# Twelve mean-aggregation graph steps with an MLP, then two graph-convolution layers

A Trainium2 kernel in raw Bass, and a series of changes to it. Each change is traced through the code, then its result is given.

The kernel builds a dense 3125 by 3125 fp16 adjacency matrix `adj` in SBUF by multiplying one-hot matrices for windows of five destination nodes, and a flag selects a general construction when the windows do not cover every edge. Each of twelve steps splits `state` into `hi` and `lo` fp16 parts, sums them over edges on the tensor engine, scales the sums to means, applies a two-layer MLP with GELU and tanh, and updates `state` in place for seven groups of up to four node tiles. Afterwards the input is added, rows are normalised, and two graph-convolution layers reuse the same PSUM banks and staging buffers. Five engines run separate instruction streams, and named semaphores with counts such as `t * NG + g + 1` order every hand-over between them.

## The inputs

The reference program's inputs, by name, type and shape:

~~~text
x: float32 [3125, 128]
src: int32 [53125]
dst: int32 [53125]
L0_gnn_W_in: float32 [128, 128]
L0_gnn_b_in: float32 [128]
L0_gnn_W1: float32 [128, 256]
L0_gnn_b1: float32 [256]
L0_gnn_W2: float32 [256, 128]
L0_gnn_b2: float32 [128]
L0_gnn_clearance: float32 [1]
L1_gnn_W1: float32 [128, 128]
L1_gnn_b1: float32 [128]
L1_gnn_W2: float32 [128, 128]
L1_gnn_b2: float32 [128]
~~~

## The kernel

This version passes the check below. Parts that the changes do not touch are left out, as marked.

~~~python
from contextlib import ExitStack
import concourse.bass as bass
from concourse import mybir
F32 = mybir.dt.float32
F16 = mybir.dt.float16
I32 = mybir.dt.int32
ALU = mybir.AluOpType
ACT = mybir.ActivationFunctionType
AX = mybir.AxisListType
NODES = 3125
P = 125
TILES = NODES // P
EDGES = 53125
FEAT = 128
HID = 256
STEPS = 12
DT = 0.5
EPS = 1e-5
GROUP_TILES = 4
GROUPS = [(g * GROUP_TILES, min(GROUP_TILES, TILES - g * GROUP_TILES)) for g in range(7)]
NG = len(GROUPS)
TAIL = NG - 1
WIN = 5
WINDOWS = NODES // WIN
WCOLS = WINDOWS // P
SLOTS = 128
CHUNK = EDGES // P
BANK_WIN = 4
BATCH = 3 * BANK_WIN
BATCHES = WINDOWS // BATCH
BLOCK = NODES // 5
HALVES = [(0, 313), (313, BLOCK - 313)]
SUB = 5
TURNS = CHUNK // SUB
SPLIT_TOP = 14
LN_SCALE = 2.0**11
def gnn_kernel(nc, x, src, dst, W_in, b_in, W1, b1, W2, b2, clearance, G1, gb1, G2, gb2, out):
    ctx = ExitStack()
    with ctx:
        def sb(name, shape, dt):
            return ctx.enter_context(nc.sbuf_tensor(name, shape, dt))
        def sem(name):
            return ctx.enter_context(nc.semaphore(name))
        rdeg_dram = nc.dram_tensor("rdeg_scratch", (NODES,), F32).ap()
        dinv_dram = nc.dram_tensor("dinv_scratch", (NODES,), F32).ap()
        deg_dram = nc.dram_tensor("deg_scratch", (NODES,), F32).ap()
        x2_dram = nc.dram_tensor("x2_scratch", (NODES, FEAT), F32).ap()
        rest_dram = nc.dram_tensor("rest_scratch", (TILES, P, NODES), F16).ap()
        adj_flat = sb("adj", [P, TILES * NODES + 1], F16)
        adj = adj_flat[:, 0:TILES * NODES].rearrange("p (k d) -> p k d", k=TILES)
        state = sb("state", [P, TILES, FEAT], F32)
        hi = sb("hi", [P, TILES, FEAT], F16)
        lo = sb("lo", [P, TILES, FEAT], F16)
        w_in = sb("w_in", [FEAT, FEAT], F32)
        w1 = sb("w1", [FEAT, HID], F32)
        w2 = sb("w2", [FEAT, 2, FEAT], F32)
        wg = sb("wg", [FEAT, 2, FEAT], F32)
        bias = sb("bias", [P, 4, FEAT], F32)
        b1c = sb("b1c", [FEAT, 2], F32)
        ident = sb("ident", [P, P], F32)
        rest_tile = sb("rest_tile", [P, GROUP_TILES * P], F16)
        cols = sb("cols", [128, 296], F32)
        flag = sb("flag", [1, 1], I32)
        scratch = sb("scratch", [128, 5587], F32)
        at = [0]
        def col(n):
            at[0] += n
            return cols[:, at[0] - n:at[0]]
        decay = col(1)
        keep = col(1)
        bound = col(STEPS + 1)
        pow2 = col(STEPS + 1)
        scale = col(STEPS + 1)
        unscale = col(STEPS + 1)
        now_unscale = col(1)
        next_scale = col(1)
        top = col(4)
        mean_var = col(TILES * 2)
        ln_a = col(TILES)
        ln_b = col(TILES)
        dinv_col = col(TILES)
        part_max = col(8)
        deg = col(TILES)
        rdeg = col(TILES)
        root = col(TILES)
        dinv = col(TILES)
        assert at[0] <= 296
        row = scratch[:, 0:NODES]
        xload = scratch[0:P, 0:TILES * FEAT].rearrange("p (k f) -> p k f", f=FEAT)
        o = TILES * FEAT
        agg = [scratch[:, o:o + 500], scratch[:, o + 500:o + 625]]
        o += 625
        hid = [scratch[:, o:o + 1000].rearrange("p (h n) -> p h n", h=2),
# ... lines 94 to 139 left out
        def place(n, like=room):
            o[0] += n
            return like[:, o[0] - n:o[0]]
# ... lines 143 to 169 left out
        total = place(1)
        assert o[0] <= TILES * NODES // 2
        ps = ctx.enter_context(nc.psum_tensor("ps", [128, 8, 512], F32))
        ps_agg = [ps[:, 0, :], ps[:, 1, :], ps[:, 2, :]]
        ps_hid = [ps[:, 3, :], ps[:, 4, :]]
        ps_out = [ps[:, 5, :], ps[:, 6, :]]
        s_x = [sem(f"x_loaded{g}") for g in range(NG)]
        s_w = sem("weights_loaded")
        s_first = sem("chunk_firsts_loaded")
        s_const = sem("constants_made")
        s_below = sem("compares_made")
        s_chunk = sem("chunks_counted")
        s_chunk_i = sem("chunk_numbers_ready")
# ... lines 183 to 203 left out
        s_v = sem("vector_chain")
        s_kc = sem("window_keys_copied")
        s_tab = sem("scale_tables_ready")
        s_lr = [sem(f"one_hots_ready{u}") for u in range(2)]
        s_mm = [sem(f"windows_multiplied{u}") for u in range(2)]
        s_ev = [sem(f"windows_stored{u}") for u in range(2)]
        s_last = [sem(f"last_window_{n}") for n in ("one_hots", "multiplied", "stored")]
        s_now = sem("step_scales_ready")
        s_hi = sem("hi_ready")
        s_lo = sem("lo_ready")
        s_agg = sem("sums_over_edges_ready")
        s_aggT = sem("means_ready")
        s_hid = sem("hidden_products_ready")
        s_gelu = sem("gelu_ready")
# ... lines 218 to 224 left out
        g_count = sem("general_count_made")
        g_conv = sem("general_chain")
        g_ready = sem("general_one_hots_ready")
        g_done = sem("general_turn_multiplied")
        g_tile = sem("general_tile_summed")
        g_restk = sem("general_rest_kept")
        g_kept = sem("general_tile_kept")
        g_store = sem("general_rest_stored")
        g_degk = sem("general_degrees_kept")
        g_degs = sem("general_degrees_stored")
        g_degl = sem("general_degrees_loaded")
        s_xr = [sem(f"x_reloaded{g}") for g in range(NG)]
        s_x2 = sem("x2_ready")
        s_x2v = sem("x2_variances_ready")
        s_x2s = sem("x2_deviations_ready")
        s_x2o = sem("x2_stored")
        s_x2i = sem("x2_reloaded")
        s_dinv = sem("dinv_row_loaded")
# ... lines 243 to 253 left out
        block = ctx.enter_context(nc.Block())
        x_v = x.rearrange("(k p) f -> p k f", p=P)
        out_v = out.rearrange("(k p) f -> p k f", p=P)
        x2_v = x2_dram.rearrange("(k p) f -> p k f", p=P)
        def tiles_of(t, g):
            k0, nt = GROUPS[g]
            return t[:, k0:k0 + nt, :].rearrange("p k f -> p (k f)")
        def window_layout(a):
            return a.rearrange("(g q d) -> q g d", g=WCOLS, q=P)
        @block.sync
        def _(sp):
            with nc.allow_non_contiguous_dma("125 single integers"):
                sp.dma_start(first_i, dst.rearrange("(p c) -> p c", c=CHUNK)[:, 0:1]).then_inc(s_first, 16)
            for g in range(NG):
                k0, nt = GROUPS[g]
                sp.dma_start(state[:, k0:k0 + nt, :], x_v[:, k0:k0 + nt, :]).then_inc(s_x[g], 16)
            sp.dma_start(w_in[:, :], W_in).then_inc(s_w, 16)
            sp.dma_start(w1[:, :], W1).then_inc(s_w, 16)
            sp.dma_start(w2[:, :, :], W2.rearrange("(h p) f -> p h f", p=FEAT)).then_inc(s_w, 16)
            sp.dma_start(wg[:, 0, :], G1).then_inc(s_w, 16)
            sp.dma_start(wg[:, 1, :], G2).then_inc(s_w, 16)
            for i, b in enumerate((b_in, b2, gb1, gb2)):
                sp.dma_start(bias[:, i, :], b.rearrange("(a f) -> a f", a=1).broadcast_to((P, FEAT))
                             ).then_inc(s_w, 16)
            with nc.allow_non_contiguous_dma("a bias of 256 as two columns"):
                sp.dma_start(b1c[:, :], b1.rearrange("(h p) -> p h", p=FEAT)).then_inc(s_w, 16)
            with nc.allow_non_contiguous_dma("one float on every partition"):
                sp.dma_start(decay, clearance.rearrange("(a f) -> a f", a=1).broadcast_to((128, 1))
                             ).then_inc(s_w, 16)
            sp.wait_ge(s_flag, 1)
            missed = sp.value_load(flag[0:1, 0:1], min_val=0, max_val=1)
            with sp.If(missed != 0):
                sp.wait_ge(s_last[2], 1)
                sp.dma_start(e_raw.bitcast(I32), dst.rearrange("(p c) -> p c", c=CHUNK)).then_inc(g_in, 16)
                sp.dma_start(e_sk.bitcast(I32), src.rearrange("(p c) -> p c", c=CHUNK)).then_inc(g_in, 16)
                with sp.Fori(0, 5) as j:
                    with sp.Fori(0, TILES) as k:
                        sp.wait_ge(g_kept, j * TILES + k + 1)
                        sp.dma_start(rest_dram[bass.ds(k, 1), :, bass.ds(j * BLOCK, BLOCK)].rearrange("k p d -> p (k d)"),
                                     g_rest).then_inc(g_store, 16)
                    sp.wait_ge(g_degk, j + 1)
                    sp.dma_start(deg_dram[bass.ds(j * BLOCK, BLOCK)].rearrange("(a n) -> a n", a=1),
                                 g_deg).then_inc(g_degs, 16)
                sp.wait_ge(g_store, 16 * 5 * TILES)
                sp.wait_ge(g_degs, 16 * 5)
                sp.dma_start(deg[0:P, :].rearrange("p (g d) -> p g d", g=WCOLS), window_layout(deg_dram)
                             ).then_inc(g_degl, 16)
# ... lines 301 to 311 left out
            def stream_rest(turn, g):
                k0, nt = GROUPS[g]
                with sp.Fori(0, TILES) as k:
                    sp.wait_ge(s_restu, (turn * NG + g) * TILES + k)
                    sp.dma_start(rest_tile[:, 0:nt * P],
                                 rest_dram[bass.ds(k, 1), :, k0 * P:(k0 + nt) * P].rearrange("k p d -> p (k d)")
                                 ).then_inc(s_rest[g], 16)
            with sp.If(missed != 0):
                with sp.Fori(0, STEPS) as t:
                    for g in range(NG):
                        stream_rest(t, g)
            sp.wait_ge(s_aggT, NG * STEPS)
            for g in range(NG):
                k0, nt = GROUPS[g]
                sp.dma_start(xload[:, k0:k0 + nt, :], x_v[:, k0:k0 + nt, :]).then_inc(s_xr[g], 16)
            sp.wait_ge(s_x2, NG)
            sp.dma_start(row, dinv_dram.rearrange("(a n) -> a n", a=1).broadcast_to((128, NODES))
                         ).then_inc(s_dinv, 16)
            sp.dma_start(x2_v, state[:, :, :]).then_inc(s_x2o, 16)
            with sp.If(missed != 0):
                for g in range(NG):
                    stream_rest(STEPS, g)
            sp.wait_ge(s_x2o, 16)
            sp.wait_ge(c_lo[1], NG)
            sp.dma_start(state[:, :, :], x2_v).then_inc(s_x2i, 16)
            with sp.If(missed != 0):
                for g in range(NG):
                    stream_rest(STEPS + 1, g)
            for g in range(NG):
                k0, nt = GROUPS[g]
                sp.wait_ge(c_use[1], g + 1)
                sp.dma_start(out_v[:, k0:k0 + nt, :], state[:, k0:k0 + nt, :]).then_inc(s_res, 16)
            sp.wait_ge(s_res, 16 * NG)
        @block.gpsimd
        def _(pool):
            big = dict(allow_small_or_imprecise_dtypes=True)
            nc.gpsimd.iota(thresholds, pattern=[[WIN, WINDOWS]], base=0, channel_multiplier=0, **big)
            nc.gpsimd.iota(wbase, pattern=[[P * WIN, WCOLS]], base=0, channel_multiplier=WIN, **big)
            nc.gpsimd.memset(ones_f, 1.0)
            nc.gpsimd.memset(ones16, 1.0).then_inc(s_const, 1)
            nc.gpsimd.memset(ident[:, :], 0.0).then_inc(s_const, 1)
            pool.wait_ge(s_const, 2)
            nc.gpsimd.affine_select(out=ident[:, :], in_=ident[:, :], compare_op=ALU.not_equal, fill=1.0,
                                    base=0, pattern=[[-1, P]], channel_multiplier=1)
            nc.gpsimd.iota(count12, pattern=[[1, 128], [0, BATCH]], base=0, channel_multiplier=0, **big
                           ).then_inc(s_const, 1)
            pool.wait_ge(s_chunk_i, 1)
            for g in range(WCOLS):
                nc.gpsimd.indirect_dma_start(
                    rows_i[:, g, :], None, dst.rearrange("(n o) -> n o", o=1),
                    bass.IndirectOffsetOnAxis(ap=chunk_i[:, g:g + 1], axis=0)).then_inc(s_rows[g], 16)
            pool.wait_ge(s_start, 1)
            for g in range(WCOLS):
                for rows, edges in ((wdst_i, dst), (wsrc_i, src)):
                    nc.gpsimd.indirect_dma_start(
                        rows[:, g, :], None, edges.rearrange("(n o) -> n o", o=1),
                        bass.IndirectOffsetOnAxis(ap=start_i[:, g:g + 1], axis=0)).then_inc(s_wedges, 16)
            pool.wait_ge(s_flag, 1)
            missed = pool.value_load(flag[0:1, 0:1], min_val=0, max_val=1)
            with pool.If(missed != 0):
                pool.wait_ge(s_last[2], 1)
                nc.gpsimd.iota(c625, pattern=[[1, BLOCK]], base=0, channel_multiplier=0, **big).then_inc(g_count, 1)
        @block.tensor
        def _(pe):
# ... lines 376 to 380 left out
            def entry_transpose(g):
                k0, nt = GROUPS[g]
                pe.wait_ge(s_y, g + 1)
                if g >= 2:
                    pe.wait_ge(s_yTc, g - 1)
                for i in range(nt):
                    mm = nc.tensor.transpose(ps[:, g % 2, i * P:(i + 1) * P], state[:, k0 + i, :], ident[:, :])
                mm.then_inc(s_yT, 1)
            def entry_product(g):
                k0, nt = GROUPS[g]
                pe.wait_ge(s_yTc, g + 1)
                if g >= 2:
                    pe.wait_ge(s_et, g - 1)
                for i in range(nt):
                    mm = nc.tensor.matmul(ps[0:P, 2 + g % 2, i * FEAT:(i + 1) * FEAT],
                                          yT[g % 2][:, i * P:(i + 1) * P], w_in[:, :], start=True, stop=True)
                mm.then_inc(s_e, 1)
            pe.wait_ge(s_const, 3)
            pe.wait_ge(s_w, 16 * 11)
            entry_transpose(0)
            for g in range(NG):
# ... lines 402 to 412 left out
            mm.then_inc(s_keysT, 1)
            pe.wait_ge(s_kc, 1)
            def window(buf, w, bank, place):
                target = bank[:, 0:TILES * BANK_WIN * WIN].rearrange("p (k c) -> p k c", k=TILES)
                return nc.tensor.matmul(target[:, :, place * WIN:(place + 1) * WIN], Lb[buf][:, :, w],
                                        Rb[buf][:, :, w].rearrange("p (k d) -> p k d", d=WIN),
                                        start=True, stop=True)
# ... lines 420 to 429 left out
            with pe.If(missed != 0):
                pe.wait_ge(s_last[2], 1)
                pe.wait_ge(g_conv, 1)
                def tile_sum(j, number, left):
                    first = (j * (TILES + 1) + number) * TURNS
                    pe.wait_ge(g_ready, first + 1)
# ... lines 436 to 475 left out
            with pe.Fori(0, STEPS) as t:
                def hidden(g):
                    n = GROUPS[g][1] * P
                    pe.wait_ge(s_aggT, t * NG + g + 1)
                    pe.wait_ge(s_gelu, t * 2 * NG + 2 * g)
                    for h in range(2):
                        nc.tensor.matmul(ps_hid[h][:, 0:n], w1[:, h * FEAT:(h + 1) * FEAT],
                                         agg[g == TAIL][:, 0:n], start=True, stop=True).then_inc(s_hid, 1)
                def outputs(g):
                    nt = GROUPS[g][1]
                    pe.wait_ge(s_gelu, t * 2 * NG + 2 * g + 2)
                    pe.wait_ge(s_tanh, t * NG + (g if g < TAIL else 0))
                    for i in range(nt):
                        for h in range(2):
                            mm = nc.tensor.matmul(ps_out[g == TAIL][0:P, i * FEAT:(i + 1) * FEAT],
                                                  hid[g == TAIL][:, h, i * P:(i + 1) * P], w2[:, h, :],
                                                  start=(h == 0), stop=(h == 1))
                    mm.then_inc(s_out, 1)
                for g in range(NG):
                    pe.wait_ge(s_aggT, t * NG + max(g - 1, 0))
                    edge_sums(t, g, s_lo, t * NG).then_inc(s_agg, 1)
                    if g >= 2:
                        outputs(g - 2)
# ... lines 499 to 505 left out
                def product(g):
                    nt = GROUPS[g][1]
                    pe.wait_ge(c_aggT[layer], g + 1)
                    if 0 < g < TAIL:
                        pe.wait_ge(c_use[layer], g)
                    for i in range(nt):
                        mm = nc.tensor.matmul(ps_out[g == TAIL][0:P, i * FEAT:(i + 1) * FEAT],
                                              agg[g == TAIL][:, i * P:(i + 1) * P], wg[:, layer, :],
                                              start=True, stop=True)
                    mm.then_inc(c_out[layer], 1)
# ... lines 516 to 529 left out
        def _(act):
            def split_hi(group, state_count, factor):
                act.wait_ge(s_upd, state_count)
                nc.scalar.activation(tiles_of(hi, group), tiles_of(state, group), ACT.Copy, scale=factor
                                     ).then_inc(s_hi, 1)
            act.wait_ge(s_var, 1)
            nc.scalar.activation(ln_a[0:P, :], ln_b[0:P, :], ACT.Sqrt).then_inc(s_std, 1)
            act.wait_ge(s_tab, 1)
            for g in range(NG):
                n = GROUPS[g][1] * FEAT
                act.wait_ge(s_eb, g + 1)
                if g >= 2:
                    act.wait_ge(s_upd, g - 1)
                nc.scalar.activation(etanh[g % 2][:, 0:n], ps[0:P, 2 + g % 2, 0:n], ACT.Tanh).then_inc(s_et, 1)
                if g >= 1:
                    split_hi(g - 1, g, scale[0:P, 0:1])
            split_hi(TAIL, NG, scale[0:P, 0:1])
            with act.Fori(0, BATCHES // 2) as i:
                for u in range(2):
                    act.wait_ge(s_mm[u], i + 1)
                    act.wait_ge(s_kc, 1)
                    nc.scalar.activation(
                        adj[:, :, bass.ds((i * 2 + u) * BATCH * WIN, BATCH * WIN)].rearrange(
                            "p k (b c) -> p b k c", b=3),
                        ps[0:P, 3 * u:3 * u + 3, 0:TILES * BANK_WIN * WIN].rearrange(
                            "p b (k c) -> p b k c", k=TILES), ACT.Copy).then_inc(s_ev[u], 1)
            act.wait_ge(s_last[1], 1)
            nc.scalar.activation(
                adj[:, :, NODES - WIN:NODES],
                ps[0:P, 6, 0:TILES * BANK_WIN * WIN].rearrange("p (k c) -> p k c", k=TILES)[:, :, 0:WIN],
                ACT.Copy).then_inc(s_last[2], 1)
            act.wait_ge(s_deg1, 1)
            nc.scalar.activation(root[0:P, :], root[0:P, :], ACT.Sqrt).then_inc(s_sqrt, 1)
            with act.Fori(0, STEPS) as t:
                def gelu(g):
                    n = GROUPS[g][1] * P
                    act.wait_ge(s_out, t * NG + (g if g < TAIL else 0))
                    for h in range(2):
                        act.wait_ge(s_hid, t * 2 * NG + 2 * g + h + 1)
                        nc.scalar.activation(hid[g == TAIL][:, h, 0:n], ps_hid[h][:, 0:n], ACT.Gelu,
                                             bias=b1c[:, h:h + 1], scale=now_unscale
                                             ).then_inc(s_gelu, 1)
                def tanh(g):
                    n = GROUPS[g][1] * FEAT
                    act.wait_ge(s_bias, t * NG + g + 1)
                    act.wait_ge(s_upd, (t + 1) * NG + g)
                    nc.scalar.activation(act_out[:, 0:n], ps_out[g == TAIL][0:P, 0:n], ACT.Tanh
                                         ).then_inc(s_tanh, 1)
                def next_hi(g):
                    split_hi(g, (t + 1) * NG + g + 1, next_scale[0:P, :])
                act.wait_ge(s_now, t + 1)
                for g in range(1, NG):
                    if g >= 2:
                        tanh(g - 2)
                    gelu(g - 1)
                gelu(TAIL)
                act.wait_ge(s_agg, (t + 1) * NG)
                for g in range(3):
                    next_hi(g)
# ... lines 589 to 592 left out
                for g in range(TAIL - 1, NG):
                    next_hi(g)
            act.wait_ge(s_x2v, 1)
            nc.scalar.activation(ln_a[0:P, :], ln_b[0:P, :], ACT.Sqrt).then_inc(s_x2s, 1)
            act.wait_ge(s_top, 1)
            act.wait_ge(c_agg[0], NG)
            for g in range(NG):
                nc.scalar.activation(tiles_of(hi, g), tiles_of(state, g), ACT.Copy, scale=top[0:P, 2:3]
                                     ).then_inc(c_hi, 1)
        @block.vector
        def _(dve):
            chain = [0]
            def link(ins):
                chain[0] += 1
                ins.then_inc(s_v, 1)
                dve.wait_ge(s_v, chain[0])
            V = nc.vector
            dve.wait_ge(s_first, 16)
            dve.wait_ge(s_const, 3)
            link(V.tensor_copy(first, first_i))
            V.tensor_scalar(below, thresholds, first, None, ALU.is_gt).then_inc(s_below, 1)
            dve.wait_ge(s_chunk, 1)
            link(V.tensor_scalar(chunk_f, ps[0:P, 7, 0:WCOLS], -1.0, 0.0, ALU.add, ALU.max))
            link(V.tensor_scalar(chunk_f, chunk_f, float(CHUNK), None, ALU.mult))
            V.tensor_copy(chunk_i, chunk_f).then_inc(s_chunk_i, 1)
            dve.wait_ge(s_w, 16 * 11)
            link(V.tensor_scalar(keep, decay, 0.0, -DT, ALU.max, ALU.mult))
            link(V.tensor_scalar(keep, keep, 1.0, None, ALU.add))
# ... lines 621 to 625 left out
            def power_of_two(dst_, inverse, src_):
                link(V.tensor_scalar(dst_.bitcast(I32), src_.bitcast(I32), 0x7F800000, None, ALU.bitwise_and))
                link(V.tensor_scalar(inverse.bitcast(I32), dst_.bitcast(I32), -1.0, float(254 << 23),
                                     ALU.mult, ALU.add))
            power_of_two(pow2, scale, bound)
            link(V.tensor_scalar(scale, scale, 2.0**SPLIT_TOP, None, ALU.mult))
            V.tensor_scalar(unscale, pow2, 2.0**-SPLIT_TOP * DT, None, ALU.mult).then_inc(s_tab, 1)
            mv = mean_var[0:P, :].rearrange("p (k s) -> p k s", s=2)
            def statistics(rows):
                for k in range(TILES):
                    if k % GROUP_TILES == 0:
                        rows(k // GROUP_TILES)
                    last = V.bn_stats(stats[:, k, :], state[:, k, :])
                link(last)
                for k in range(TILES):
                    last = V.bn_aggr(mv[:, k, :], stats[:, k, :])
                link(last)
                return V.tensor_scalar(ln_b[0:P, :], mv[:, :, 1], EPS, None, ALU.add)
            statistics(lambda g: dve.wait_ge(s_x[g], 16)).then_inc(s_var, 1)
            dve.wait_ge(s_std, 1)
            link(V.reciprocal(ln_a[0:P, :], ln_a[0:P, :]))
            link(V.scalar_tensor_tensor(out=ln_b[0:P, :], in0=mv[:, :, 0], scalar=-1.0, in1=ln_a[0:P, :],
                                        op0=ALU.mult, op1=ALU.mult))
            for g, (k0, nt) in enumerate(GROUPS):
                for k in range(k0, k0 + nt):
                    last = V.tensor_scalar(state[:, k, :], state[:, k, :], ln_a[0:P, k:k + 1], ln_b[0:P, k:k + 1],
                                           ALU.mult, ALU.add)
                last.then_inc(s_y, 1)
# ... lines 654 to 660 left out
            V.tensor_copy(start_i, start_f).then_inc(s_start, 1)
            def split_lo(group, hi_count, factor):
                dve.wait_ge(s_hi, hi_count)
                V.scalar_tensor_tensor(out=tiles_of(lo, group), in0=tiles_of(state, group), scalar=factor,
                                       in1=tiles_of(hi, group), op0=ALU.mult, op1=ALU.subtract).then_inc(s_lo, 1)
            def bias_of(row_, nt):
                return bias[:, row_:row_ + 1, :].broadcast_to((P, nt, FEAT))
            def entry_copy(g):
                n = GROUPS[g][1] * P
                dve.wait_ge(s_yT, g + 1)
                if g >= 2:
                    dve.wait_ge(s_e, g - 1)
                V.tensor_scalar(yT[g % 2][:, 0:n], ps[:, g % 2, 0:n], 0.0, None, ALU.max).then_inc(s_yTc, 1)
            def entry_bias(g):
                nt = GROUPS[g][1]
                dve.wait_ge(s_e, g + 1)
                p_ = ps[0:P, 2 + g % 2, 0:nt * FEAT].rearrange("p (k f) -> p k f", f=FEAT)
                V.tensor_tensor(p_, p_, bias_of(0, nt), ALU.add).then_inc(s_eb, 1)
            def entry_state(g):
                n = GROUPS[g][1] * FEAT
                dve.wait_ge(s_et, g + 1)
                V.tensor_scalar(tiles_of(state, g), etanh[g % 2][:, 0:n], 1 / DT, None, ALU.mult).then_inc(s_upd, 1)
            entry_copy(0)
            for g in range(NG):
# ... lines 685 to 716 left out
            link(V.scalar_tensor_tensor(out=keyf, in0=keyf, scalar=1.0, in1=inside, op0=ALU.add, op1=ALU.mult))
            V.tensor_scalar(keyf, keyf, -1.0, None, ALU.add).then_inc(s_keys, 1)
            dve.wait_ge(s_degsum, 1)
            link(V.tensor_copy(total, ps[0:P, 7, 8:9]))
            V.tensor_scalar(flag[0:1, 0:1], total[0:1, :], float(EDGES), None, ALU.not_equal).then_inc(s_flag, 1)
            dve.wait_ge(s_keysT, 1)
            for n_, t_ in enumerate((src_lo, key)):
                V.tensor_copy(t_[:, 0:4 * P], ps[:, 2 * n_, 0:4 * P])
                last = V.tensor_copy(t_[:, 4 * P:5 * P], ps[:, 2 * n_ + 1, 0:P])
            last.then_inc(s_kc, 1)
            dve.wait_ge(s_kc, 1)
            def one_hots(u, first_window, nw):
                for buf, keys in ((Lb[u], src_lo), (Rb[u], key)):
                    m = buf.shape[1]
                    k_ = keys[:, bass.ds(first_window, nw)].rearrange("p (o w) -> p o w", o=1).broadcast_to((128, m, nw))
                    last_ = V.tensor_tensor(buf[:, :, 0:nw], count12[:, 0:m, 0:nw], k_, ALU.is_equal)
                return last_
# ... lines 734 to 740 left out
            with dve.If(missed != 0):
# ... lines 742 to 746 left out
                V.memset(g_one, 1.0)
                V.memset(g_zero, 0.0).then_inc(g_conv, 1)
                dve.wait_ge(g_conv, 1)
                def turns(j, number, with_left):
                    first_turn = (j * (TILES + 1) + number) * TURNS
                    with dve.Fori(0, TURNS) as c:
                        dve.wait_ge(g_conv, j * per_block + number + 2)
                        dve.wait_ge(g_done, first_turn + c)
                        for s in range(SUB):
                            at_ = bass.ds(c * SUB + s, 1)
                            if with_left:
                                V.tensor_scalar(gL[:, s, :], c625[:, 0:128], e_sk[:, at_], None, ALU.is_equal)
                            last_ = V.tensor_scalar(gR[:, s, :], c625, e_dst[:, at_], None, ALU.is_equal)
                        last_.then_inc(g_ready, 1)
                    dve.wait_ge(g_tile, j * (TILES + 1) + number + 1)
                per_block = TILES + 2
                with dve.Fori(0, 5) as j:
                    V.tensor_copy(e_sk, e_src).then_inc(g_conv, 1)
                    with dve.Fori(0, TILES) as k:
                        turns(j, k, True)
                        dve.wait_ge(g_store, (j * TILES + k) * 16)
                        for b, (c0, n_) in enumerate(HALVES):
                            last = V.tensor_copy(g_rest[:, c0:c0 + n_], ps[0:P, b, 0:n_])
                        last.then_inc(g_restk, 1)
                        dve.wait_ge(g_restk, j * TILES + k + 1)
                        for b, (c0, n_) in enumerate(HALVES):
                            last = V.tensor_tensor(
                                adj[:, bass.ds(k, 1), bass.ds(j * BLOCK + c0, n_)].rearrange("p k d -> p (k d)"),
                                ps[0:P, b, 0:n_], g_rest[:, c0:c0 + n_], ALU.subtract)
                        last.then_inc(g_kept, 1)
                        V.tensor_scalar(e_sk, e_sk, -float(P), None, ALU.add).then_inc(g_conv, 1)
                    turns(j, TILES, False)
                    dve.wait_ge(g_degs, j * 16)
                    for b, (c0, n_) in enumerate(HALVES):
                        last = V.tensor_copy(g_deg[:, c0:c0 + n_], ps[0:1, b, 0:n_])
                    last.then_inc(g_degk, 1)
                    V.tensor_scalar(e_dst, e_dst, -float(BLOCK), None, ALU.add).then_inc(g_conv, 1)
                dve.wait_ge(g_degl, 16)
            V.tensor_scalar(root[0:P, :], deg[0:P, :], 1.0, None, ALU.add).then_inc(s_deg1, 1)
            link(V.tensor_scalar(rdeg[0:P, :], deg[0:P, :], 1.0, None, ALU.max))
            link(V.reciprocal(rdeg[0:P, :], rdeg[0:P, :]))
            dve.wait_ge(s_sqrt, 1)
            V.reciprocal(dinv[0:P, :], root[0:P, :]).then_inc(s_norms, 1)
            dve.wait_ge(s_norms_in, 32)
            with dve.Fori(0, STEPS) as t:
                def means(g):
                    k0, nt = GROUPS[g]
                    n_ = nt * P
                    dve.wait_ge(s_agg, t * NG + g + 1)
                    dve.wait_ge(s_hid, t * 2 * NG + (2 * g if g < TAIL else 0))
                    V.tensor_tensor(agg[g == TAIL][:, 0:n_], ps_agg[2 if g == TAIL else g % 2][:, 0:n_],
                                    row[:, k0 * P:k0 * P + n_], ALU.mult).then_inc(s_aggT, 1)
                def add_bias(g):
                    nt = GROUPS[g][1]
                    dve.wait_ge(s_out, t * NG + g + 1)
                    p_ = ps_out[g == TAIL][0:P, 0:nt * FEAT].rearrange("p (k f) -> p k f", f=FEAT)
                    V.tensor_tensor(p_, p_, bias_of(1, nt), ALU.add).then_inc(s_bias, 1)
                def update(g):
                    n_ = GROUPS[g][1] * FEAT
                    dve.wait_ge(s_tanh, t * NG + g + 1)
                    V.scalar_tensor_tensor(out=tiles_of(state, g), in0=tiles_of(state, g), scalar=keep[0:P, :],
                                           in1=act_out[:, 0:n_], op0=ALU.mult, op1=ALU.add).then_inc(s_upd, 1)
                def next_lo(g):
                    split_lo(g, (t + 1) * NG + g + 1, next_scale[0:P, :])
                dve.wait_ge(s_hi, (t + 1) * NG)
                dve.wait_ge(s_lo, (t + 1) * NG)
                V.tensor_scalar(now_unscale, unscale[:, bass.ds(t, 1)], 1.0, None, ALU.mult)
                V.tensor_scalar(next_scale, scale[:, bass.ds(t + 1, 1)], 1.0, None, ALU.mult).then_inc(s_now, 1)
                for g in range(TAIL):
                    if g >= 2:
                        add_bias(g - 2)
                        update(g - 2)
                    means(g)
                means(TAIL)
                add_bias(TAIL - 2)
                update(TAIL - 2)
                dve.wait_ge(s_now, t + 1)
                for g in range(3):
                    next_lo(g)
                add_bias(TAIL - 1)
                update(TAIL - 1)
                for g in range(3, TAIL - 1):
                    next_lo(g)
# ... lines 830 to 835 left out
            diag = aflat[:, 0:(TILES - 1) * step].rearrange("p (k r) -> p k r", r=step)[:, :, 0:P]
            V.tensor_tensor(diag, diag, ident[:, :].rearrange("p (o d) -> p o d", o=1).broadcast_to((P, TILES - 1, P)),
                            ALU.add)
            corner = aflat[:, (TILES - 1) * step:(TILES - 1) * step + P]
            V.tensor_tensor(corner, corner, ident[:, :], ALU.add).then_inc(s_diag, 1)
            dve.wait_ge(s_upd, (STEPS + 1) * NG)
            for g in range(NG):
                dve.wait_ge(s_xr[g], 16)
                V.scalar_tensor_tensor(out=tiles_of(state, g), in0=tiles_of(state, g), scalar=DT,
                                       in1=tiles_of(xload, g), op0=ALU.mult, op1=ALU.add).then_inc(s_x2, 1)
            dve.wait_ge(s_x2, NG)
            statistics(lambda g: None).then_inc(s_x2v, 1)
            dve.wait_ge(s_x2s, 1)
            link(V.reciprocal(ln_a[0:P, :], ln_a[0:P, :]))
            link(V.scalar_tensor_tensor(out=ln_a[0:P, :], in0=ln_a[0:P, :], scalar=LN_SCALE, in1=dinv_col[0:P, :],
                                        op0=ALU.mult, op1=ALU.mult))
            link(V.scalar_tensor_tensor(out=ln_b[0:P, :], in0=mv[:, :, 0], scalar=-1.0, in1=ln_a[0:P, :],
                                        op0=ALU.mult, op1=ALU.mult))
            for g, (k0, nt) in enumerate(GROUPS):
                t_ = lnt[g % 2]
                n_ = nt * FEAT
# ... lines 857 to 864 left out
            for layer in range(2):
                def scaled(g):
                    k0, nt = GROUPS[g]
                    n_ = nt * P
                    dve.wait_ge(c_agg[layer], g + 1)
                    if 0 < g < TAIL:
                        dve.wait_ge(c_out[layer], g)
                    V.tensor_tensor(agg[g == TAIL][:, 0:n_], ps_agg[2 if g == TAIL else g % 2][:, 0:n_],
                                    row[:, k0 * P:k0 * P + n_], ALU.mult).then_inc(c_aggT[layer], 1)
                def rows_out(g):
                    k0, nt = GROUPS[g]
                    n_ = nt * FEAT
                    dve.wait_ge(c_out[layer], g + 1)
                    p_ = ps_out[g == TAIL][0:P, 0:n_].rearrange("p (k f) -> p k f", f=FEAT)
                    a_ = act_out[:, 0:n_].rearrange("p (k f) -> p k f", f=FEAT)
                    back = 1 / LN_SCALE if layer == 0 else top[0:P, 3:4]
                    ins = V.scalar_tensor_tensor(out=a_, in0=p_, scalar=back, in1=bias_of(2 + layer, nt),
                                                 op0=ALU.mult, op1=ALU.add)
                    if layer == 0:
                        ins.then_inc(c_use[0], 1)
                        dve.wait_ge(c_use[0], g + 1)
                        d_ = dinv_col[0:P, k0:k0 + nt].rearrange("p (k o) -> p k o", o=1).broadcast_to((P, nt, FEAT))
                        link(V.scalar_tensor_tensor(out=state[:, k0:k0 + nt, :], in0=a_, scalar=0.0, in1=d_,
                                                    op0=ALU.max, op1=ALU.mult))
                        V.tensor_reduce(part_max[0:P, g:g + 1], tiles_of(state, g), AX.X, ALU.max)
                    else:
                        link(ins)
                        V.tensor_tensor(tiles_of(state, g), tiles_of(state, g), act_out[:, 0:n_], ALU.add
                                        ).then_inc(c_use[1], 1)
                        dve.wait_ge(c_use[1], g + 1)
                if layer == 0:
                    dve.wait_ge(s_dinv, 16)
                    dve.wait_ge(s_x2o, 16)
                for g in range(NG):
                    scaled(g)
                    if g == 0 and layer == 1:
                        dve.wait_ge(s_x2i, 16)
                    if g >= 1:
                        rows_out(g - 1)
                rows_out(TAIL)
                if layer == 0:
                    link(V.memset(ones_row, 1.0))
                    V.tensor_reduce(part_max[0:P, 7:8], part_max[0:P, 0:NG], AX.X, ALU.max).then_inc(s_mx, 1)
                    dve.wait_ge(s_mxT, 1)
                    V.tensor_reduce(top[0:1, 0:1], ps[0:1, 7, 0:P], AX.X, ALU.max).then_inc(s_mx, 1)
                    dve.wait_ge(s_mxT, 2)
                    link(V.tensor_scalar(top[:, 0:1], ps[:, 7, 128:129], 2.0**-100, None, ALU.max))
                    power_of_two(top[:, 1:2], top[:, 2:3], top[:, 0:1])
                    link(V.tensor_scalar(top[:, 3:4], top[:, 1:2], 2.0**-SPLIT_TOP, None, ALU.mult))
                    V.tensor_scalar(top[:, 2:3], top[:, 2:3], 2.0**SPLIT_TOP, None, ALU.mult).then_inc(s_top, 1)
                    dve.wait_ge(s_top, 1)
                    for g in range(NG):
# ... lines 917 to 920 left out
_INS = ["x", "src", "dst", "L0_gnn_W_in", "L0_gnn_b_in", "L0_gnn_W1", "L0_gnn_b1", "L0_gnn_W2", "L0_gnn_b2",
        "L0_gnn_clearance", "L1_gnn_W1", "L1_gnn_b1", "L1_gnn_W2", "L1_gnn_b2"]
_OUTS = [((NODES, FEAT), "float32")]
def kernel(**inputs):
# ... lines 925 to 930 left out
    for name in _INS:
        a = _np.ascontiguousarray(inputs[name])
        arrays[f"in_{name}_dram"] = a
        args.append(nc.dram_tensor(f"in_{name}_dram", a.shape, _mybir.dt.from_np(a.dtype), kind="ExternalInput").ap())
    for i, (shape, dtype) in enumerate(_OUTS):
        dt = _mybir.dt.from_np(_np.dtype(dtype))
        args.append(nc.dram_tensor(f"out_{i}_dram", shape, dt, kind="ExternalOutput").ap())
# ... lines 938 to 942 left out
~~~

## The check

Each version is built for the chip and then run in the instruction-level simulator with its race detector on. The run must end, and the outputs must be finite and agree with the reference within bounds. A version can fail by a data race (a PSUM bank conflict among them), a semaphore race, a deadlock, NaN or inf, wrong values, a read of memory that it has not written, or a refusal by the build. The simulator fills memory that was never written with NaN and refuses most reads of bytes that still belong to an earlier tile.

## Change 1, to the kernel above

This one passes the check and is taken as given; a later change starts from it.

~~~diff
--- before.py
+++ after.py
@@ -750,7 +750,6 @@
                 def turns(j, number, with_left):
                     first_turn = (j * (TILES + 1) + number) * TURNS
                     with dve.Fori(0, TURNS) as c:
-                        dve.wait_ge(g_conv, j * per_block + number + 2)
                         dve.wait_ge(g_done, first_turn + c)
                         for s in range(SUB):
                             at_ = bass.ds(c * SUB + s, 1)
@@ -762,6 +761,7 @@
                 per_block = TILES + 2
                 with dve.Fori(0, 5) as j:
                     V.tensor_copy(e_sk, e_src).then_inc(g_conv, 1)
+                    dve.wait_ge(g_conv, j * per_block + 2)
                     with dve.Fori(0, TILES) as k:
                         turns(j, k, True)
                         dve.wait_ge(g_store, (j * TILES + k) * 16)
~~~

## Change 2, to the kernel above

~~~diff
--- before.py
+++ after.py
@@ -809,7 +809,6 @@
                 def next_lo(g):
                     split_lo(g, (t + 1) * NG + g + 1, next_scale[0:P, :])
                 dve.wait_ge(s_hi, (t + 1) * NG)
-                dve.wait_ge(s_lo, (t + 1) * NG)
                 V.tensor_scalar(now_unscale, unscale[:, bass.ds(t, 1)], 1.0, None, ALU.mult)
                 V.tensor_scalar(next_scale, scale[:, bass.ds(t + 1, 1)], 1.0, None, ALU.mult).then_inc(s_now, 1)
                 for g in range(TAIL):
~~~

The vector engine's wait on `s_lo` at the top of each step, ahead of the writes of `now_unscale` and `next_scale`, is removed. Two things are to be checked: whether every `gelu` read of `now_unscale` is finished when the remaining `s_hi` wait passes, and whether the previous step's `split_lo` reads of `next_scale` are finished before it is overwritten.

`split_hi` raises `s_hi` seven times before the loop and seven times per step, so `(t + 1) * NG` is the whole count at the top of step `t`: 14 at `t` = 1. On the scalar engine `next_hi(TAIL)` is issued behind every `gelu` of its step, and the Trainium skill's page "TensorE: Matmul & The Clock Gate" gives that queue as strict FIFO. The reads of `now_unscale` are finished when the wait passes.

In step 0, `next_lo(TAIL)` reads `next_scale` as its scalar, waits itself for `s_hi` at 7 + 6 + 1 = 14, and announces its end on `s_lo` alone. The wait at the top of step 1 asks for the same 14, so it is already met. Behind that 14 stands `act.wait_ge(s_upd, state_count)` with 14, which reaches back to the vector engine's `update(TAIL)`; `next_lo(TAIL)` comes after it.

The write of `next_scale` is therefore unordered against that read, a data race. The strict FIFO vector queue starts the older instruction first, but the detector asks for a wait that covers its end.

Verdict: it fails with a data race.

Result: the version failed with a data race.

~~~text
RaceCondition: Single-core race (core 0)
WRITE(cols) without proper synchronization with prior op READ(cols) which is DVE instruction #306, but this WRITE is only synchronized with DVE instructions through #304.
Prior Instruction I-3693 : DVE TensorScalarPtr wait:S[hi_ready]>=R[DVE_tmp_3690] out=[dt.float16@lo_set+3072:[[3200, 125], [1, 128]]] in=[dt.float32@state_set+3072:[[3200, 125], [1, 128]], dt.float32@cols_set+55:[[296, 125], [1, 1]], dt.float16@hi_set+3072:[[3200, 125], [1, 128]]] op0=AluOpType.mult reverse0=False op1=AluOpType.subtract reverse1=False apply_transpose=False is_tensor_scalar_addr=False is_scalar_tensor_tensor=True is_tensor_tensor_scan=False negate_second_output=False  update:S[lo_ready]++1
[cut]
~~~

## Change 3, on top of change 1

~~~diff
--- before.py
+++ after.py
@@ -59,7 +59,7 @@
         b1c = sb("b1c", [FEAT, 2], F32)
         ident = sb("ident", [P, P], F32)
         rest_tile = sb("rest_tile", [P, GROUP_TILES * P], F16)
-        cols = sb("cols", [128, 296], F32)
+        cols = sb("cols", [128, 292], F32)
         flag = sb("flag", [1, 1], I32)
         scratch = sb("scratch", [128, 5587], F32)
         at = [0]
@@ -72,8 +72,6 @@
         pow2 = col(STEPS + 1)
         scale = col(STEPS + 1)
         unscale = col(STEPS + 1)
-        now_unscale = col(1)
-        next_scale = col(1)
         top = col(4)
         mean_var = col(TILES * 2)
         ln_a = col(TILES)
@@ -84,7 +82,7 @@
         rdeg = col(TILES)
         root = col(TILES)
         dinv = col(TILES)
-        assert at[0] <= 296
+        assert at[0] <= 292
         row = scratch[:, 0:NODES]
         xload = scratch[0:P, 0:TILES * FEAT].rearrange("p (k f) -> p k f", f=FEAT)
         o = TILES * FEAT
@@ -208,7 +206,6 @@
         s_mm = [sem(f"windows_multiplied{u}") for u in range(2)]
         s_ev = [sem(f"windows_stored{u}") for u in range(2)]
         s_last = [sem(f"last_window_{n}") for n in ("one_hots", "multiplied", "stored")]
-        s_now = sem("step_scales_ready")
         s_hi = sem("hi_ready")
         s_lo = sem("lo_ready")
         s_agg = sem("sums_over_edges_ready")
@@ -277,9 +274,8 @@
                              ).then_inc(s_w, 16)
             with nc.allow_non_contiguous_dma("a bias of 256 as two columns"):
                 sp.dma_start(b1c[:, :], b1.rearrange("(h p) -> p h", p=FEAT)).then_inc(s_w, 16)
-            with nc.allow_non_contiguous_dma("one float on every partition"):
-                sp.dma_start(decay, clearance.rearrange("(a f) -> a f", a=1).broadcast_to((128, 1))
-                             ).then_inc(s_w, 16)
+            sp.dma_start(decay, clearance.rearrange("(a f) -> a f", a=1).broadcast_to((128, 1))
+                         ).then_inc(s_w, 16)
             sp.wait_ge(s_flag, 1)
             missed = sp.value_load(flag[0:1, 0:1], min_val=0, max_val=1)
             with sp.If(missed != 0):
@@ -547,7 +543,6 @@
             with act.Fori(0, BATCHES // 2) as i:
                 for u in range(2):
                     act.wait_ge(s_mm[u], i + 1)
-                    act.wait_ge(s_kc, 1)
                     nc.scalar.activation(
                         adj[:, :, bass.ds((i * 2 + u) * BATCH * WIN, BATCH * WIN)].rearrange(
                             "p k (b c) -> p b k c", b=3),
@@ -567,7 +562,7 @@
                     for h in range(2):
                         act.wait_ge(s_hid, t * 2 * NG + 2 * g + h + 1)
                         nc.scalar.activation(hid[g == TAIL][:, h, 0:n], ps_hid[h][:, 0:n], ACT.Gelu,
-                                             bias=b1c[:, h:h + 1], scale=now_unscale
+                                             bias=b1c[:, h:h + 1], scale=unscale[:, bass.ds(t, 1)]
                                              ).then_inc(s_gelu, 1)
                 def tanh(g):
                     n = GROUPS[g][1] * FEAT
@@ -576,8 +571,7 @@
                     nc.scalar.activation(act_out[:, 0:n], ps_out[g == TAIL][0:P, 0:n], ACT.Tanh
                                          ).then_inc(s_tanh, 1)
                 def next_hi(g):
-                    split_hi(g, (t + 1) * NG + g + 1, next_scale[0:P, :])
-                act.wait_ge(s_now, t + 1)
+                    split_hi(g, (t + 1) * NG + g + 1, scale[0:P, bass.ds(t + 1, 1)])
                 for g in range(1, NG):
                     if g >= 2:
                         tanh(g - 2)
@@ -775,12 +769,14 @@
                                 ps[0:P, b, 0:n_], g_rest[:, c0:c0 + n_], ALU.subtract)
                         last.then_inc(g_kept, 1)
                         V.tensor_scalar(e_sk, e_sk, -float(P), None, ALU.add).then_inc(g_conv, 1)
+                        dve.wait_ge(g_conv, j * per_block + k + 3)
                     turns(j, TILES, False)
                     dve.wait_ge(g_degs, j * 16)
                     for b, (c0, n_) in enumerate(HALVES):
                         last = V.tensor_copy(g_deg[:, c0:c0 + n_], ps[0:1, b, 0:n_])
                     last.then_inc(g_degk, 1)
                     V.tensor_scalar(e_dst, e_dst, -float(BLOCK), None, ALU.add).then_inc(g_conv, 1)
+                    dve.wait_ge(g_conv, j * per_block + TILES + 3)
                 dve.wait_ge(g_degl, 16)
             V.tensor_scalar(root[0:P, :], deg[0:P, :], 1.0, None, ALU.add).then_inc(s_deg1, 1)
             link(V.tensor_scalar(rdeg[0:P, :], deg[0:P, :], 1.0, None, ALU.max))
@@ -807,11 +803,7 @@
                     V.scalar_tensor_tensor(out=tiles_of(state, g), in0=tiles_of(state, g), scalar=keep[0:P, :],
                                            in1=act_out[:, 0:n_], op0=ALU.mult, op1=ALU.add).then_inc(s_upd, 1)
                 def next_lo(g):
-                    split_lo(g, (t + 1) * NG + g + 1, next_scale[0:P, :])
-                dve.wait_ge(s_hi, (t + 1) * NG)
-                dve.wait_ge(s_lo, (t + 1) * NG)
-                V.tensor_scalar(now_unscale, unscale[:, bass.ds(t, 1)], 1.0, None, ALU.mult)
-                V.tensor_scalar(next_scale, scale[:, bass.ds(t + 1, 1)], 1.0, None, ALU.mult).then_inc(s_now, 1)
+                    split_lo(g, (t + 1) * NG + g + 1, scale[0:P, bass.ds(t + 1, 1)])
                 for g in range(TAIL):
                     if g >= 2:
                         add_bias(g - 2)
@@ -820,7 +812,6 @@
                 means(TAIL)
                 add_bias(TAIL - 2)
                 update(TAIL - 2)
-                dve.wait_ge(s_now, t + 1)
                 for g in range(3):
                     next_lo(g)
                 add_bias(TAIL - 1)
~~~

Steps read `scale` and `unscale` directly, dropping `now_unscale`, `next_scale`, `s_now` and their waits; a `s_kc` wait and a DMA guard go, `cols` shrinks, and `g_conv` waits are added. Two things are to be checked: whether `update` overwrites `state` only after `split_hi` and `split_lo` have read it, and whether the table columns are complete before each read at `t` or `t + 1`.

In a step `add_bias(g)` raises `s_bias`, `tanh(g)` waits for `t * NG + g + 1` of it and raises `s_tanh`, and `update(g)` waits for the same count of `s_tanh`. The previous step's `split_hi` calls precede that `tanh(g)` on the scalar queue, and its `split_lo` calls precede that `add_bias(g)` on the vector queue. The Trainium skill's page "TensorE: Matmul & The Clock Gate" gives both queues as strict FIFO, so both reads of `state` end before `update(g)` writes.

`link` waits out the final write of `scale`. `unscale` follows and raises `s_tab`, awaited by the scalar engine before its first `split_hi`. Each table has 13 columns, and `t + 1` ends at 12.

`col` hands out 291 of 292 columns. The tensor engine still waits for `s_kc` ahead of the windows behind `s_mm`. Eleven loads still raise `s_w`. `g_conv` starts at 1 and gains 27 per block, standing at `j * per_block + k + 3` after each subtraction and at `j * per_block + TILES + 3` after the `e_dst` shift, as the added waits ask.

Verdict: it passes the check.

Result: the version passed the check.

## Change 4, on top of change 3

~~~diff
--- before.py
+++ after.py
@@ -171,7 +171,7 @@
         ps_agg = [ps[:, 0, :], ps[:, 1, :], ps[:, 2, :]]
         ps_hid = [ps[:, 3, :], ps[:, 4, :]]
         ps_out = [ps[:, 5, :], ps[:, 6, :]]
-        s_x = [sem(f"x_loaded{g}") for g in range(NG)]
+        s_x = sem("x_loaded")
         s_w = sem("weights_loaded")
         s_first = sem("chunk_firsts_loaded")
         s_const = sem("constants_made")
@@ -230,7 +230,7 @@
         g_degk = sem("general_degrees_kept")
         g_degs = sem("general_degrees_stored")
         g_degl = sem("general_degrees_loaded")
-        s_xr = [sem(f"x_reloaded{g}") for g in range(NG)]
+        s_xr = sem("x_reloaded")
         s_x2 = sem("x2_ready")
         s_x2v = sem("x2_variances_ready")
         s_x2s = sem("x2_deviations_ready")
@@ -263,7 +263,7 @@
                 sp.dma_start(first_i, dst.rearrange("(p c) -> p c", c=CHUNK)[:, 0:1]).then_inc(s_first, 16)
             for g in range(NG):
                 k0, nt = GROUPS[g]
-                sp.dma_start(state[:, k0:k0 + nt, :], x_v[:, k0:k0 + nt, :]).then_inc(s_x[g], 16)
+                sp.dma_start(state[:, k0:k0 + nt, :], x_v[:, k0:k0 + nt, :]).then_inc(s_x, 16)
             sp.dma_start(w_in[:, :], W_in).then_inc(s_w, 16)
             sp.dma_start(w1[:, :], W1).then_inc(s_w, 16)
             sp.dma_start(w2[:, :, :], W2.rearrange("(h p) f -> p h f", p=FEAT)).then_inc(s_w, 16)
@@ -274,8 +274,9 @@
                              ).then_inc(s_w, 16)
             with nc.allow_non_contiguous_dma("a bias of 256 as two columns"):
                 sp.dma_start(b1c[:, :], b1.rearrange("(h p) -> p h", p=FEAT)).then_inc(s_w, 16)
-            sp.dma_start(decay, clearance.rearrange("(a f) -> a f", a=1).broadcast_to((128, 1))
-                         ).then_inc(s_w, 16)
+            with nc.allow_non_contiguous_dma("one float on every partition"):
+                sp.dma_start(decay, clearance.rearrange("(a f) -> a f", a=1).broadcast_to((128, 1))
+                             ).then_inc(s_w, 16)
             sp.wait_ge(s_flag, 1)
             missed = sp.value_load(flag[0:1, 0:1], min_val=0, max_val=1)
             with sp.If(missed != 0):
@@ -319,7 +320,7 @@
             sp.wait_ge(s_aggT, NG * STEPS)
             for g in range(NG):
                 k0, nt = GROUPS[g]
-                sp.dma_start(xload[:, k0:k0 + nt, :], x_v[:, k0:k0 + nt, :]).then_inc(s_xr[g], 16)
+                sp.dma_start(xload[:, k0:k0 + nt, :], x_v[:, k0:k0 + nt, :]).then_inc(s_xr, 16)
             sp.wait_ge(s_x2, NG)
             sp.dma_start(row, dinv_dram.rearrange("(a n) -> a n", a=1).broadcast_to((128, NODES))
                          ).then_inc(s_dinv, 16)
@@ -635,7 +636,7 @@
                     last = V.bn_aggr(mv[:, k, :], stats[:, k, :])
                 link(last)
                 return V.tensor_scalar(ln_b[0:P, :], mv[:, :, 1], EPS, None, ALU.add)
-            statistics(lambda g: dve.wait_ge(s_x[g], 16)).then_inc(s_var, 1)
+            statistics(lambda g: dve.wait_ge(s_x, 16 * (g + 1))).then_inc(s_var, 1)
             dve.wait_ge(s_std, 1)
             link(V.reciprocal(ln_a[0:P, :], ln_a[0:P, :]))
             link(V.scalar_tensor_tensor(out=ln_b[0:P, :], in0=mv[:, :, 0], scalar=-1.0, in1=ln_a[0:P, :],
@@ -831,7 +832,7 @@
             V.tensor_tensor(corner, corner, ident[:, :], ALU.add).then_inc(s_diag, 1)
             dve.wait_ge(s_upd, (STEPS + 1) * NG)
             for g in range(NG):
-                dve.wait_ge(s_xr[g], 16)
+                dve.wait_ge(s_xr, 16 * (g + 1))
                 V.scalar_tensor_tensor(out=tiles_of(state, g), in0=tiles_of(state, g), scalar=DT,
                                        in1=tiles_of(xload, g), op0=ALU.mult, op1=ALU.add).then_inc(s_x2, 1)
             dve.wait_ge(s_x2, NG)
@@ -890,8 +891,9 @@
                     scaled(g)
                     if g == 0 and layer == 1:
                         dve.wait_ge(s_x2i, 16)
-                    if g >= 1:
-                        rows_out(g - 1)
+                    if g >= 2:
+                        rows_out(g - 2)
+                rows_out(TAIL - 1)
                 rows_out(TAIL)
                 if layer == 0:
                     link(V.memset(ones_row, 1.0))
~~~

The per-group semaphores `s_x` and `s_xr` each become one counted semaphore, `rows_out` runs one group later, and a DMA guard returns. Two things are to be checked: whether reaching `16 * (g + 1)` means that group `g`'s own load has landed, and whether the waits on `c_out` in `scaled` and `c_use` in `product` can all be met in the new order.

Seven loads of `state` are issued by the sync engine one after another, each adding 16 to `s_x`, with no wait between them. Their slowest dimension is 125, so each runs on 5 engines, the largest divisor up to 16. The Trainium skill's page "DMA: Bandwidth & Descriptors" states that the sequencer then writes the other 11 increments at once. Seven loads give 77 before any data lands, so the vector engine's first wait on `s_x`, at 16 for group 0, can be met by later loads. Only the full 112 means that all seven loads have landed; at 16 `bn_stats` can read unloaded `state`. This is a semaphore race, and `s_xr` repeats it.

In the convolution layers `scaled(2)` waits for `c_out` at 2, which `product(1)` raises. `product(1)` waits for `c_use` at 1, which `rows_out(0)` raises, and `rows_out(0)` now stands behind `scaled(2)`. That circle would deadlock, but the opening statistics wait on `s_x` long before, so the semaphore race is met first.

Verdict: it fails with a semaphore race.

Result: the version failed with a semaphore race.

~~~text
SemaphoreRace: DVE (I-3067) waits for semaphore $100 x_loaded >= 16, which can be met by SP (I-53) (incremented it to 16) and also by SP (I-59) (incremented it to 112): on hardware the wait may pass after either.
~~~
